# Reordered step plan for the adapter chains and the attention half-steps, with an early Gelu activation and per-chunk register loads on the scalar engine

A Trainium2 kernel in raw Bass, reviewed for correctness before it was run.

## The reference

~~~python
import numpy as np
import jax
import jax.numpy as jnp
def _softmax(x, axis=-1):
    return jax.nn.softmax(x, axis=axis)
def _gelu(x):
    return jax.nn.gelu(x, approximate=True)
def _silu(x):
    return jax.nn.silu(x)
def _sigmoid(x):
    return jax.nn.sigmoid(x)
def _layernorm(x, axis=-1, eps=1e-05):
    m = jnp.mean(x, axis=axis, keepdims=True)
    v = jnp.var(x, axis=axis, keepdims=True)
    return (x - m) / jnp.sqrt(v + eps)
def _scatter_add(tgt, idx, src, axis=0):
    return tgt.at[idx].add(src)
def _segment_sum(src, seg, n):
    return jax.ops.segment_sum(src, seg, n)
kernel_name = 'mk_cond_seq_d4_seqx_r8_6e42ae'
def setup_inputs(seed: int=0):
    np.random.seed(seed)
    _w = jnp.asarray
    def _rec_inputs():
        import jax
        import jax.numpy as jnp
        _rk = jax.random.key(seed)
        x = -1.528e-05 + 0.9999 * jax.random.normal(jax.random.fold_in(_rk, 1), (32, 32, 256), jnp.float32)
        _lenS = 32 - jax.random.randint(jax.random.fold_in(_rk, 7), (32,), 0, max(1, 32 // 4) + 1, jnp.int32)
        _lenS2 = 32 - jax.random.randint(jax.random.fold_in(_rk, 8), (32,), 0, max(1, 32 // 4) + 1, jnp.int32)
        itok_B_1_2 = jax.random.randint(jax.random.fold_in(_rk, 11), (32,), 1, 3, jnp.int32)
        itok_B_17_1546 = jax.random.randint(jax.random.fold_in(_rk, 13), (32,), 17, 1547, jnp.int32)
        return (x, itok_B_1_2, itok_B_17_1546, _lenS)
    x, itok_B_1_2, itok_B_17_1546, _lenS = _rec_inputs()
    def _L0_cond_setup():
        import jax, jax.numpy as jnp
        import numpy as np
        H = 256
        K = 128
        R = 3
        B = 8
        S = 256
        LN_EPS = 1e-05
        key = jax.random.key(seed)
        ks = jax.random.split(key, 8)
        sd_d = 1.0 / np.sqrt(H)
        sd_u = 1.0 / np.sqrt(K)
        return {'role': jax.random.randint(ks[0], (B,), 0, R), 'hidden_states': jax.random.normal(ks[1], (B, S, H), dtype=jnp.float32), 'W_down': jax.random.uniform(ks[2], (R, H, K), jnp.float32, -sd_d, sd_d), 'b_down': jax.random.uniform(ks[3], (R, K), jnp.float32, -sd_d, sd_d), 'W_up': jax.random.uniform(ks[4], (R, K, H), jnp.float32, -sd_u, sd_u), 'b_up': jax.random.uniform(ks[5], (R, H), jnp.float32, -sd_u, sd_u), 'gamma': jnp.ones((R, H), jnp.float32), 'beta': jnp.zeros((R, H), jnp.float32)}
    _L0_cond_all = _L0_cond_setup()
    _L0_cond_in = {k: v for k, v in _L0_cond_all.items() if k in ('W_down', 'b_down', 'W_up', 'b_up', 'gamma', 'beta')}
    del _L0_cond_all
    def _L1_cond_setup():
        import jax, jax.numpy as jnp
        import numpy as np
        B, T, V = (8, 64, 256)
        H = 4 * V
        key = jax.random.key(seed)
        ks = jax.random.split(key, 16)
        s = lambda n: 1.0 / np.sqrt(n)
        inp = {'x': jax.random.uniform(ks[0], (B, T, V), dtype=jnp.float32), 'lens': jax.random.randint(ks[1], (B,), 1, T, dtype=jnp.int64), 'target_codes': jax.random.randint(ks[2], (B,), 0, V, dtype=jnp.int64), 'Wq': jax.random.normal(ks[3], (V, V), jnp.float32) * s(V), 'Wk': jax.random.normal(ks[4], (V, V), jnp.float32) * s(V), 'Wv': jax.random.normal(ks[5], (V, V), jnp.float32) * s(V), 'Wp': jax.random.normal(ks[6], (V, V), jnp.float32) * s(V), 'bp': jnp.zeros((V,), jnp.float32), 'cW1': jax.random.normal(ks[7], (V, H), jnp.float32) * s(V), 'cb1': jnp.zeros((H,), jnp.float32), 'cW2': jax.random.normal(ks[8], (H, V), jnp.float32) * s(H), 'cb2': jnp.zeros((V,), jnp.float32), 'mW1': jax.random.normal(ks[9], (2 * V, H), jnp.float32) * s(2 * V), 'mb1': jnp.zeros((H,), jnp.float32), 'mW2': jax.random.normal(ks[10], (H, V), jnp.float32) * s(H), 'mb2': jnp.zeros((V,), jnp.float32)}
        return inp
    _L1_cond_all = _L1_cond_setup()
    _L1_cond_in = {k: v for k, v in _L1_cond_all.items() if k in ('Wq', 'Wk', 'Wv', 'Wp', 'bp', 'cW1', 'cb1', 'cW2', 'cb2', 'mW1', 'mb1', 'mW2', 'mb2')}
    del _L1_cond_all
    def _L2_cond_setup():
        import jax, jax.numpy as jnp
        import numpy as np
        H = 256
        K = 128
        R = 3
        B = 8
        S = 256
        LN_EPS = 1e-05
        key = jax.random.key(seed)
        ks = jax.random.split(key, 8)
        sd_d = 1.0 / np.sqrt(H)
        sd_u = 1.0 / np.sqrt(K)
        return {'role': jax.random.randint(ks[0], (B,), 0, R), 'hidden_states': jax.random.normal(ks[1], (B, S, H), dtype=jnp.float32), 'W_down': jax.random.uniform(ks[2], (R, H, K), jnp.float32, -sd_d, sd_d), 'b_down': jax.random.uniform(ks[3], (R, K), jnp.float32, -sd_d, sd_d), 'W_up': jax.random.uniform(ks[4], (R, K, H), jnp.float32, -sd_u, sd_u), 'b_up': jax.random.uniform(ks[5], (R, H), jnp.float32, -sd_u, sd_u), 'gamma': jnp.ones((R, H), jnp.float32), 'beta': jnp.zeros((R, H), jnp.float32)}
    _L2_cond_all = _L2_cond_setup()
    _L2_cond_in = {k: v for k, v in _L2_cond_all.items() if k in ('W_down', 'b_down', 'W_up', 'b_up', 'gamma', 'beta')}
    del _L2_cond_all
    def _L3_cond_setup():
        import jax, jax.numpy as jnp
        import numpy as np
        B, S, H = (8, 256, 256)
        BN = 128
        E = 3
        LN_EPS = 1e-05
        key = jax.random.key(seed)
        ks = jax.random.split(key, 8)
        stream = jax.random.randint(ks[0], (B,), 0, E, dtype=jnp.int32)
        hidden_states = jax.random.normal(ks[1], (B, S, H), dtype=jnp.float32)
        W_down = jax.random.normal(ks[2], (E, H, BN), dtype=jnp.float32) * 0.02
        b_down = jnp.zeros((E, BN), dtype=jnp.float32)
        W_up = jax.random.normal(ks[3], (E, BN, H), dtype=jnp.float32) * 0.02
        b_up = jnp.zeros((E, H), dtype=jnp.float32)
        ln_w = jnp.ones((E, H), dtype=jnp.float32)
        ln_b = jnp.zeros((E, H), dtype=jnp.float32)
        return {'stream': stream, 'hidden_states': hidden_states, 'W_down': W_down, 'b_down': b_down, 'W_up': W_up, 'b_up': b_up, 'ln_w': ln_w, 'ln_b': ln_b}
    _L3_cond_all = _L3_cond_setup()
    _L3_cond_in = {k: v for k, v in _L3_cond_all.items() if k in ('W_down', 'b_down', 'W_up', 'b_up', 'ln_w', 'ln_b')}
    del _L3_cond_all
    return {'x': x, 'itok_B_1_2': itok_B_1_2, 'itok_B_17_1546': itok_B_17_1546, '_lenS': _lenS, 'L0_cond_W_down': _L0_cond_in['W_down'], 'L0_cond_b_down': _L0_cond_in['b_down'], 'L0_cond_W_up': _L0_cond_in['W_up'], 'L0_cond_b_up': _L0_cond_in['b_up'], 'L0_cond_gamma': _L0_cond_in['gamma'], 'L0_cond_beta': _L0_cond_in['beta'], 'L1_cond_Wq': _L1_cond_in['Wq'], 'L1_cond_Wk': _L1_cond_in['Wk'], 'L1_cond_Wv': _L1_cond_in['Wv'], 'L1_cond_Wp': _L1_cond_in['Wp'], 'L1_cond_bp': _L1_cond_in['bp'], 'L1_cond_cW1': _L1_cond_in['cW1'], 'L1_cond_cb1': _L1_cond_in['cb1'], 'L1_cond_cW2': _L1_cond_in['cW2'], 'L1_cond_cb2': _L1_cond_in['cb2'], 'L1_cond_mW1': _L1_cond_in['mW1'], 'L1_cond_mb1': _L1_cond_in['mb1'], 'L1_cond_mW2': _L1_cond_in['mW2'], 'L1_cond_mb2': _L1_cond_in['mb2'], 'L2_cond_W_down': _L2_cond_in['W_down'], 'L2_cond_b_down': _L2_cond_in['b_down'], 'L2_cond_W_up': _L2_cond_in['W_up'], 'L2_cond_b_up': _L2_cond_in['b_up'], 'L2_cond_gamma': _L2_cond_in['gamma'], 'L2_cond_beta': _L2_cond_in['beta'], 'L3_cond_W_down': _L3_cond_in['W_down'], 'L3_cond_b_down': _L3_cond_in['b_down'], 'L3_cond_W_up': _L3_cond_in['W_up'], 'L3_cond_b_up': _L3_cond_in['b_up'], 'L3_cond_ln_w': _L3_cond_in['ln_w'], 'L3_cond_ln_b': _L3_cond_in['ln_b']}
def reference(x, itok_B_1_2, itok_B_17_1546, _lenS, L0_cond_W_down, L0_cond_b_down, L0_cond_W_up, L0_cond_b_up, L0_cond_gamma, L0_cond_beta, L1_cond_Wq, L1_cond_Wk, L1_cond_Wv, L1_cond_Wp, L1_cond_bp, L1_cond_cW1, L1_cond_cb1, L1_cond_cW2, L1_cond_cb2, L1_cond_mW1, L1_cond_mb1, L1_cond_mW2, L1_cond_mb2, L2_cond_W_down, L2_cond_b_down, L2_cond_W_up, L2_cond_b_up, L2_cond_gamma, L2_cond_beta, L3_cond_W_down, L3_cond_b_down, L3_cond_W_up, L3_cond_b_up, L3_cond_ln_w, L3_cond_ln_b):
    import jax
    import jax.numpy as jnp
    def _L0_cond_ref(role, hidden_states, W_down, b_down, W_up, b_up, gamma, beta):
        import jax, jax.numpy as jnp
        import numpy as np
        H = 256
        K = 128
        R = 3
        B = 8
        S = 256
        LN_EPS = 1e-05
        h = jnp.einsum('bsh,bhk->bsk', hidden_states, W_down[role]) + b_down[role][:, None, :]
        h = jax.nn.gelu(h, approximate=False)
        u = jnp.einsum('bsk,bkh->bsh', h, W_up[role]) + b_up[role][:, None, :]
        y = hidden_states + u
        mean = jnp.mean(y, axis=-1, keepdims=True)
        var = jnp.mean(jnp.square(y - mean), axis=-1, keepdims=True)
        yn = (y - mean) * jax.lax.rsqrt(var + LN_EPS)
        return yn * gamma[role][:, None, :] + beta[role][:, None, :]
    def _L1_cond_ref(x, lens, target_codes, Wq, Wk, Wv, Wp, bp, cW1, cb1, cW2, cb2, mW1, mb1, mW2, mb2):
        import jax, jax.numpy as jnp
        import numpy as np
        B, T, V = (8, 64, 256)
        H = 4 * V
        scale = V ** (-0.5)
        q = x @ Wq
        k = x @ Wk
        v = x @ Wv
        attn = jnp.einsum('btd,bTd->btT', q, k) * scale
        attn = jax.nn.softmax(attn, axis=-1)
        attn_out = jnp.einsum('btT,bTd->btd', attn, v) @ Wp + bp
        target_embed = jax.nn.one_hot(target_codes, V, dtype=x.dtype)[:, None, :]
        cms_out = jax.nn.gelu(attn_out @ cW1 + cb1, approximate=False) @ cW2 + cb2
        cms_out = cms_out + target_embed
        concat = jnp.concatenate([attn_out, cms_out], axis=-1)
        modifier = jax.nn.gelu(concat @ mW1 + mb1, approximate=False) @ mW2 + mb2
        out = jnp.clip(x + cms_out + modifier, 0.0, 1.0)
        return out
    def _L2_cond_ref(role, hidden_states, W_down, b_down, W_up, b_up, gamma, beta):
        import jax, jax.numpy as jnp
        import numpy as np
        H = 256
        K = 128
        R = 3
        B = 8
        S = 256
        LN_EPS = 1e-05
        h = jnp.einsum('bsh,bhk->bsk', hidden_states, W_down[role]) + b_down[role][:, None, :]
        h = jax.nn.gelu(h, approximate=False)
        u = jnp.einsum('bsk,bkh->bsh', h, W_up[role]) + b_up[role][:, None, :]
        y = hidden_states + u
        mean = jnp.mean(y, axis=-1, keepdims=True)
        var = jnp.mean(jnp.square(y - mean), axis=-1, keepdims=True)
        yn = (y - mean) * jax.lax.rsqrt(var + LN_EPS)
        return yn * gamma[role][:, None, :] + beta[role][:, None, :]
    def _L3_cond_ref(stream, hidden_states, W_down, b_down, W_up, b_up, ln_w, ln_b):
        import jax, jax.numpy as jnp
        import numpy as np
        B, S, H = (8, 256, 256)
        BN = 128
        E = 3
        LN_EPS = 1e-05
        Wd = W_down[stream]
        bd = b_down[stream]
        Wu = W_up[stream]
        bu = b_up[stream]
        g = ln_w[stream]
        b = ln_b[stream]
        residual = hidden_states
        h = jnp.einsum('bsh,bhk->bsk', hidden_states, Wd) + bd[:, None, :]
        h = jax.nn.gelu(h, approximate=False)
        h = jnp.einsum('bsk,bkh->bsh', h, Wu) + bu[:, None, :]
        h = residual + h
        mean = jnp.mean(h, axis=-1, keepdims=True)
        var = jnp.mean(jnp.square(h - mean), axis=-1, keepdims=True)
        h = (h - mean) * jax.lax.rsqrt(var + LN_EPS)
        return h * g[:, None, :] + b[:, None, :]
    x = _L0_cond_ref(itok_B_1_2, x, L0_cond_W_down, L0_cond_b_down, L0_cond_W_up, L0_cond_b_up, L0_cond_gamma, L0_cond_beta)
    x = _L1_cond_ref(x, _lenS, itok_B_17_1546, L1_cond_Wq, L1_cond_Wk, L1_cond_Wv, L1_cond_Wp, L1_cond_bp, L1_cond_cW1, L1_cond_cb1, L1_cond_cW2, L1_cond_cb2, L1_cond_mW1, L1_cond_mb1, L1_cond_mW2, L1_cond_mb2)
    x = _L2_cond_ref(itok_B_1_2, x, L2_cond_W_down, L2_cond_b_down, L2_cond_W_up, L2_cond_b_up, L2_cond_gamma, L2_cond_beta)
    x = _L3_cond_ref(itok_B_1_2, x, L3_cond_W_down, L3_cond_b_down, L3_cond_W_up, L3_cond_b_up, L3_cond_ln_w, L3_cond_ln_b)
    return x
_drawn_inputs = setup_inputs
def setup_inputs(seed=0):
    import zlib
    import numpy as np
    out = dict(_drawn_inputs(seed))
    spreads = {'L0_cond_gamma': (1.0, 0.2),
     'L0_cond_beta': (0.0, 0.1),
     'L1_cond_bp': (0.0, 0.1),
     'L1_cond_cb1': (0.0, 0.1),
     'L1_cond_cb2': (0.0, 0.1),
     'L1_cond_mb1': (0.0, 0.1),
     'L1_cond_mb2': (0.0, 0.1),
     'L2_cond_gamma': (1.0, 0.2),
     'L2_cond_beta': (0.0, 0.1),
     'L3_cond_b_down': (0.0, 0.68),
     'L3_cond_b_up': (0.0, 0.1),
     'L3_cond_ln_w': (1.0, 0.2),
     'L3_cond_ln_b': (0.0, 0.1)}
    factors = {'L0_cond_b_down': 3.024}
    for name, (base, spread) in spreads.items():
        noise = np.random.default_rng([zlib.crc32(name.encode()), seed]).standard_normal(out[name].shape)
        drawn = base * np.exp(spread * noise) if base else spread * noise
        out[name] = jnp.asarray(drawn.astype(out[name].dtype))
    for name, factor in factors.items():
        out[name] = (out[name] * factor).astype(out[name].dtype)
    return out
~~~

## The kernel before

This version passed the check below.

Parts that the change does not touch are left out, as marked.

~~~python
from contextlib import ExitStack
import concourse.bass as bass
from concourse import mybir
F32 = mybir.dt.float32
F32R = mybir.dt.float32r
I32 = mybir.dt.int32
U32 = mybir.dt.uint32
ALU = mybir.AluOpType
ACT = mybir.ActivationFunctionType
X_AXIS = mybir.AxisListType.X
P = 128
B, S, D = 32, 32, 256
N = B * S
R = 3
KD = D // P
HID = 4 * D
JT = HID // P
HALF = N // 2
G = HALF // P
WB = P // S
CHUNKS = (B + R * (WB - 1)) // WB
POS = B + WB
LN_EPS = 1e-5
SCALE = float(D) ** -0.5
BD, GAMMA0, BETA0, GAMMA2, BETA2 = (0, 1, 2), 3, 5, 7, 9
PER_ROLE = 11
BP = PER_ROLE * R
CB1, CB2 = BP + KD, BP + KD + JT
MB1, MB2 = CB2 + KD, CB2 + KD + JT
ROWS = MB2 + KD
XSLOTS, YSLOTS, WSLOTS, TSLOTS = 3, 4, 4, 6
PHASES = ((0, HALF), (HALF, HALF), (0, HALF), (HALF, HALF // 2), (HALF + HALF // 2, HALF // 2))
DVE_PIECES = 2
STAGE = 3
def plan():
    steps = [("fold_transpose", 0), ("order",), ("fold_transpose", 1), ("fold", 0), ("vectors",)]
    def ticks(stages, t, lo, hi):
        for name, late in stages:
            c = lo + t - late
            if lo <= c < hi:
                steps.append((name[:-1], int(name[-1]), c))
    first = (("center0", 3), ("up0", 2), ("down0", 1), ("turn0", 4), ("load0", 0))
    last = (("center2", 2), ("up2", 1), ("turn2", 3), ("down2", 0), ("load2", -1), ("up3", 5), ("finish3", 6), ("down3", 4))
    def tick0(t):
        ticks(first, t, 0, CHUNKS)
    for t in range(10):
        tick0(t)
        if t in (2, 5):
            steps.append(("weights", (2, 5).index(t)))
        if t == 3:
            steps.append(("fold", 1))
    steps.extend([("tokens", 0), ("project", 0)])
    tick0(10)
    steps.extend([("scores", 0)])
    tick0(11)
    tick0(12)
    steps.extend([("mix", 0), ("weights", 2)])
    tick0(13)
    steps.extend([("attend", 0), ("tokens", 1), ("project", 1), ("weights", 3)])
    steps.extend([("hidden", 0, j) for j in range(2)])
    steps.extend([("scores", 1)])
    steps.extend([("hidden", 0, j) for j in range(2, 5)])
    steps.extend([("mix", 1)])
    steps.extend([("hidden", 0, j) for j in range(5, 6)])
    steps.extend([("attend", 1)])
    steps.extend([("hidden", 0, j) for j in range(6, 8)])
    steps.extend([("weights", 4), ("outer", 0, 0), ("weights", 5)])
    for j in range(JT):
        steps.append(("hidden", 1, j))
        if j in (1, 4):
            steps.append(("weights", 6 + (j == 4)))
    steps.extend([("outer", 1, 0), ("weights", 8)])
    for j in range(JT):
        steps.append(("hidden", 2, j))
        if j == 3:
            steps.append(("weights", 9))
    steps.extend([("outer", 2, 0)])
    def with_chain(phase, lo, hi):
        units = [("hidden", phase, j) for j in range(JT)] + [("outer", phase, q) for q in range(4)]
        count = hi - lo + 7
        done = 0
        for n, unit in enumerate(units):
            steps.append(unit)
            while done * len(units) < (n + 1) * count:
                ticks(last, done - 1, lo, hi)
                done += 1
    with_chain(3, 0, 4)
    with_chain(4, 4, 6)
    for t in range(-1, CHUNKS - 6 + 6):
        ticks(last, t, 6, CHUNKS)
    return steps
def build(nc, a, out):
    steps = plan()
    with ExitStack() as ctx:
        at = [(nc.sbuf_base + 31) // 32 * 32]
        def place(name, shape, dt, offset=None):
            size = 4
            for n in shape[1:]:
                size *= n
            size = (size + 31) // 32 * 32
            if offset is None:
                offset = at[0]
                at[0] += size
            return nc.alloc_sbuf_tensor_at(name, shape, dt, offset=offset)
        def sem(name):
            return ctx.enter_context(nc.semaphore(name))
        bank = [ctx.enter_context(nc.psum_tensor(f"bank{b}", [P, 512], F32)) for b in range(8)]
        ident = place("ident", [P, P], F32)
        pos_row = place("pos_row", [P, POS], F32)
        chunk4_row = place("chunk4_row", [P, CHUNKS], F32)
        role_row = place("role_row", [P, R, B], F32)
        four_row = place("four_row", [P, R, 8], F32)
        tok_col = place("tok_col", [P, 1], F32)
        role_in = place("role_in", [P, CHUNKS, R], F32)
        part_col = place("part_col", [P, 1], F32)
        part_col2 = place("part_col2", [P, 1], F32)
        seq_col = place("seq_col", [P, 1], F32)
        seq_from = place("seq_from", [P, WB - 1], F32)
        past = place("past", [P, WB - 1], F32)
        spare_col = place("spare_col", [P, 1], F32)
        tok_spare = place("tok_spare", [P, 1], F32)
        power = place("power", [P, 1], F32)
        roles_i = place("roles_i", [P, B], I32)
        role_col_i = place("role_col_i", [B, 2], I32)
        roles = place("roles", [P, B], F32)
        keys = place("keys", [P, B], F32)
        key_col = place("key_col", [B, 1], F32)
        below = place("below", [B, B], F32)
        pos_col = place("pos_col", [B, 1], F32)
        sorts = place("sorts", [B, POS], F32)
        spread = place("spread", [B, 2, P], F32)
        is_role = place("is_role", [P, R, B], F32)
        count = place("count", [P, R], F32)
        more = place("more", [P, R, 8], F32)
        wins = place("wins", [P, R], F32)
        ends4 = place("ends4", [P, 2], F32)
        short = place("short", [P, 2], F32)
        later = place("later", [P, 2, CHUNKS], F32)
        chunk_role = place("chunk_role", [P, CHUNKS], F32)
        start = place("start", [P, CHUNKS], F32)
        end = place("end", [P, CHUNKS], F32)
        start_tok_i = place("start_tok_i", [P, CHUNKS], I32)
        chunk_role_i = place("chunk_role_i", [P, CHUNKS], I32)
        order = place("order", [P, 2, POS], F32)
        reach = place("reach", [P, CHUNKS, POS], F32)
        seq_at = place("seq_at", [P, CHUNKS], F32)
        from_row_i = place("from_row_i", [P, CHUNKS], U32)
        valid = place("valid", [P, CHUNKS], F32)
        row_at = place("row_at", [P, CHUNKS], F32)
        row_at_i = place("row_at_i", [P, CHUNKS], U32)
        role_hot = place("role_hot", [P, CHUNKS, R], F32)
        vec_rows = place("vec_rows", [ROWS, P], F32)
        vecs = place("vecs", [P, ROWS], F32)
        picked = place("picked", [P, PER_ROLE, CHUNKS, R], F32)
        chunk_vecs = place("chunk_vecs", [P, PER_ROLE, CHUNKS], F32)
        target = place("target", [P, KD, POS], F32)
        stage = [place(f"stage{i}", [P, HID], F32) for i in range(STAGE)]
        wdA = [place(f"wdA{i}", [P, KD, P], F32) for i in range(WSLOTS)]
        wuA = [place(f"wuA{i}", [P, D], F32) for i in range(WSLOTS)]
        wdB = [place(f"wdB{i}", [P, KD, P], F32) for i in range(WSLOTS)]
        wuB = [place(f"wuB{i}", [P, D], F32) for i in range(WSLOTS)]
# ... lines 162 to 307 left out
        def half_of(phase):
            lo, width = PHASES[phase]
            return lo // HALF, slice(lo % HALF, lo % HALF + width)
        def rows(w, t):
            return a[w][t * P:(t + 1) * P, :]
# ... lines 313 to 333 left out
        def _(sp):
# ... lines 335 to 352 left out
            def adapter_weights(layer, c):
# ... lines 354 to 363 left out
                sp.dma_start(down[slot][:, :, :],
                             a[down_w[layer]].rearrange("r (k p) n -> r p k n", p=P)[bass.ds(r, 1), :, :, :]
                             .rearrange("r p k n -> (r p) k n")).then_inc(done[slot], 16)
                sp.dma_start(up[slot][:, :],
                             a[up_w[layer]][bass.ds(r, 1), :, :].rearrange("r p n -> (r p) n")).then_inc(done[slot], 16)
            sp.wait_ge(constants, 1)
            for n, w in enumerate(("L0_cond_b_up", "L2_cond_b_up", "L3_cond_b_up")):
                sp.dma_start(bu_rows[32 * n:32 * n + R, :], a[w]).then_inc(bu_in, 16)
            sp.wait_ge(chunks_ready, 1)
            for c in range(CHUNKS):
                role.append(sp.value_load(chunk_role_i[0:1, c:c + 1], min_val=0, max_val=R - 1))
                adapter_weights(0, c)
                if c in (1, 4, 6, 8):
# ... lines 377 to 379 left out
            for c in range(WSLOTS):
                adapter_weights(2, c)
                adapter_weights(3, c)
            for p in range(4, len(pieces)):
                piece(p)
            for c in range(WSLOTS, CHUNKS):
# ... lines 386 to 388 left out
        def _(pe):
            read = [None] * 8
            def take(b, done, value):
                if read[b]:
                    pe.wait_ge(*read[b])
                read[b] = (done, value)
            def split_matmul(dst, w, x, first, last):
                pe.matmul(dst, w[0], x[0], start=first, stop=False)
                pe.matmul(dst, w[0], x[1], start=False, stop=False)
                return pe.matmul(dst, w[1], x[0], start=False, stop=last)
            def vectors():
                pe.wait_ge(constants, 1)
                pe.wait_ge(vectors_in, 12 * 16)
                take(0, vectors_ready, 1)
                pe.transpose(bank[0][:, 0:ROWS], vec_rows[:, :], ident[0:ROWS, 0:ROWS]).then_inc(vectors_ps, 1)
            def find_order():
# ... lines 405 to 410 left out
                mm.then_inc(order_ps, 1)
            def fold_transpose(part):
                pe.wait_ge(constants, 1)
                for n, (slot, half) in ((0, (0, 0)), (1, (0, 1))) if part == 0 else ((2, (1, 0)),):
# ... lines 415 to 420 left out
                    tr.then_inc(wT_ps, 1)
            def fold(n):
                left, right = (("q", "k"), ("v", None))[n]
                take(2 * n + 1, fold_ready, n + 1)
# ... lines 425 to 440 left out
            def down(layer, c):
                b = chain_bank(layer, c)
                if layer == 3:
                    take(b, sumB_ready, c + 1)
                    pe.wait_ge(wB_in[c % WSLOTS], 32 * (c // WSLOTS + 1))
                    pe.wait_ge(zB_ready, c + 1)
                    w, x, done = wdB[c % WSLOTS], zB[c % XSLOTS], downB_ps
                else:
                    i = lane_a(layer, c)
# ... lines 450 to 452 left out
                    pe.wait_ge(xA_ready, i + 1)
                    w, x, done = wdA[i % WSLOTS], xA[i % XSLOTS], downA_ps
                if layer:
                    for m in range(KD):
                        pe.transpose(bank[b][:, m * P:(m + 1) * P], x[:, m, :], ident[:, :])
                for k in range(KD):
                    mm = pe.matmul(bank[b][:, D:D + P], w[:, k, :], x[:, k, :], start=(k == 0), stop=(k == KD - 1))
                mm.then_inc(done, 1)
            def up(layer, c):
                dst = bank[chain_bank(layer, c)][:, 0:D]
                if layer == 3:
                    pe.wait_ge(resB_ready, c + 1)
                    h, w, done = hB[c % XSLOTS], wuB[c % WSLOTS], upB_ps
                else:
                    i = lane_a(layer, c)
                    pe.wait_ge(hA_ready if layer == 0 else resA_ready, c + 1)
                    h, w, done = hA[i % XSLOTS], wuA[i % WSLOTS], upA_ps
                if c == 0 and layer == 0:
                    pe.wait_ge(bu_ready, 1)
                    pe.wait_ge(hot_ready, 1)
                lo = 32 * (0, 2, 3).index(layer)
                pe.matmul(dst, hot[lo:lo + R, c, :], bu[0][lo:lo + R, :], start=True, stop=False)
                pe.matmul(dst, hot[lo:lo + R, c, :], bu[1][lo:lo + R, :], start=False, stop=False)
                pe.matmul(dst, h[:, :], w[:, :], start=False, stop=True).then_inc(done, 1)
            def turn(layer, c):
                b, i = turn_bank(layer, c), lane_a(layer, c)
# ... lines 479 to 483 left out
            def windows_done(h):
                pe.wait_ge(x1_window, KD * (6 if h == 0 else CHUNKS))
            def tokens(h):
                windows_done(h)
                for q in range(2):
                    take(2 + q, tokens_ready, 2 * h + q + 1)
                    for n in range(2):
                        for m in range(KD):
                            lo = h * HALF + (2 * q + n) * P
                            tr = pe.transpose(bank[2 + q][:, n * D + m * P:n * D + (m + 1) * P],
                                              x1T[:, m, lo:lo + P], ident[:, :])
                    tr.then_inc(tokens_ps, 1)
            def pair(w, x, done, read_by, h):
                for m in range(KD):
                    take(m, read_by, KD * h + m + 1)
                    for k in range(KD):
                        mm = split_matmul(bank[m][:, :], [v[:, k, m * P:(m + 1) * P] for v in w],
                                          [v[:, k, :] for v in x], k == 0, k == KD - 1)
                    mm.then_inc(done, 1)
            def project(h):
                pe.wait_ge(fold_ready, 1)
                pe.wait_ge(x1_split, h + 1)
                pair(wqk, x1, project_ps, y_ready, h)
            def scores(h):
                pe.wait_ge(y_ready, KD * (h + 1))
                take(2, dots_copied, h + 1)
# ... lines 510 to 514 left out
                mm.then_inc(scores_ps, 1)
            def mix(h):
                pe.wait_ge(tokens_ready, 2 * (h + 1))
                pe.wait_ge(probs_ready, h + 1)
                for m in range(KD):
# ... lines 520 to 523 left out
                    mm.then_inc(mix_ps, 1)
            def attend(h):
                pe.wait_ge(fold_ready, 2)
                pe.wait_ge(z_ready, KD * (h + 1))
                pair(wvp, z, attend_ps, ao_ready, h)
            def hidden(phase, j):
                (h, cols), n = half_of(phase), phase * JT + j
                b = ring_bank(phase, j)
                take(b, g_high, n + 1)
                if phase < 2:
                    pe.wait_ge(w_ready, KD)
                    pe.wait_ge(ao_ready, KD * (h + 1))
                    w, x = cw1, [(ao[h], k) for k in range(KD)]
                else:
                    pe.wait_ge(w_ready, 8)
                    pe.wait_ge(cms_ready, KD * (h + 1))
                    w, x = mw1, [(ao[h], k) for k in range(KD)] + [(cms[h], k) for k in range(KD)]
                for k, (v, kk) in enumerate(x):
                    mm = split_matmul(bank[b][:, 0:PHASES[phase][1]], [u[:, k, j * P:(j + 1) * P] for u in w],
                                      [u[:, kk, cols] for u in v], k == 0, k == len(x) - 1)
                mm.then_inc(hidden_ps, 1)
            def outer(phase, part):
                w = cw2 if phase < 2 else mw2
                if part == 0:
                    for m in range(KD):
                        if phase < 2:
                            take(m, cms_full_ready, KD * phase + m + 1)
                        else:
                            take(m, x2_sum, KD * (phase - 2) + m + 1)
                    pe.wait_ge(w_ready, 4 if phase < 2 else 10)
                tiles = range(JT) if phase < 3 else range(2 * part, 2 * part + 2)
                width = PHASES[phase][1]
                for k in tiles:
                    pe.wait_ge(g_ready, phase * JT + k + 1)
                    for m in range(KD):
                        mm = split_matmul(bank[m][:, 0:width], [v[:, k, m * P:(m + 1) * P] for v in w],
                                          [v[:, k, 0:width] for v in g], k == 0, k == JT - 1)
                        if k == JT - 1:
                            mm.then_inc(outer_ps, 1)
            do = {"vectors": vectors, "order": find_order, "fold_transpose": fold_transpose, "fold": fold,
                  "load": load, "down": down, "up": up, "turn": turn, "tokens": tokens, "project": project, "scores": scores, "mix": mix, "attend": attend,
                  "hidden": hidden, "outer": outer}
            for name, *args in steps:
                if name in do:
                    do[name](*args)
        @block.scalar
        def _(act):
            act.wait_ge(constants, 2)
            act.wait_ge(ids_in, 48)
            act.copy(spread[:, 0, :], part_col[0:B, :].to_broadcast([B, P]))
            act.copy(spread[:, 1, :], role_col_i[:, 1:2].to_broadcast([B, P])).then_inc(spread_ready, 1)
            for kind, w in enumerate(("L0_cond_b_down", "L2_cond_b_down", "L3_cond_b_down")):
                act.dma_start(vec_rows[R * kind:R * (kind + 1), :], a[w]).then_inc(vectors_in, 16)
            for v, w in ((GAMMA0, "L0_cond_gamma"), (BETA0, "L0_cond_beta"), (GAMMA2, "L2_cond_gamma"),
                         (BETA2, "L2_cond_beta")):
                act.dma_start(vec_rows[R * v:R * (v + KD), :],
                              a[w].rearrange("r (m f) -> (r m) f", f=P)).then_inc(vectors_in, 16)
            first_tok = []
            def vectors():
                act.wait_ge(hot_col_ready, 1)
                act.copy(hot[:, :, :], hot_col[:, :].unsqueeze(2).to_broadcast([P, CHUNKS, P])).then_inc(hot_ready, 1)
                act.wait_ge(chunks_ready, 1)
                for c in range(CHUNKS):
                    first_tok.append(act.value_load(start_tok_i[0:1, c:c + 1], min_val=0, max_val=N))
                act.wait_ge(vectors_ps, 1)
                act.copy(vecs[:, :], bank[0][:, 0:ROWS]).then_inc(vectors_ready, 1)
            def find_order():
                act.wait_ge(order_ps, 1)
                act.copy(order[:, :, :].rearrange("p a b -> p (a b)"), bank[1][:, 0:2 * POS]).then_inc(order_ready, 1)
                for row, w, n in ((BP, "L1_cond_bp", KD), (CB1, "L1_cond_cb1", JT), (CB2, "L1_cond_cb2", KD),
                                  (MB1, "L1_cond_mb1", JT), (MB2, "L1_cond_mb2", KD)):
                    act.dma_start(vec_rows[row:row + n, :], a[w].rearrange("(n p) -> n p", p=P)).then_inc(vectors_in, 16)
            def fold_transpose(part):
                for n, w in ((0, "q"), (1, "k")) if part == 0 else ((2, "v"),):
                    act.wait_ge(wT_ps, n + 1)
                    act.copy(wT[w][:, :, :].rearrange("p t n -> p (t n)"), bank[2 + n][:, :]).then_inc(wT_ready, 1)
            def fold(n):
                act.wait_ge(fold_ps, n + 1)
                act.copy((wqk, wvp)[n][0][:, :, :].rearrange("p k n -> p (k n)"), bank[2 * n + 1][:, :]).then_inc(fold_high, 1)
            def load(layer, c):
                if layer:
                    return
                act.wait_ge(xT_ps, c + 1)
                if c >= XSLOTS:
                    act.wait_ge(downA_ps, c - XSLOTS + 1)
                act.copy(xA[c % XSLOTS][:, :, :].rearrange("p k n -> p (k n)"),
                         bank[chain_bank(0, c)][:, 0:D]).then_inc(xA_ready, 1)
            def down(layer, c):
                src = bank[chain_bank(layer, c)][:, D:D + P]
                if layer == 3:
                    act.wait_ge(downB_ps, c + 1)
                    if c >= XSLOTS:
                        act.wait_ge(upB_ps, c - XSLOTS + 1)
                    if c >= YSLOTS:
                        act.wait_ge(out_done[c % YSLOTS], 16 * (c // YSLOTS))
                    dst, done = hB[c % XSLOTS], None
                else:
                    i = lane_a(layer, c)
                    act.wait_ge(downA_ps, i + 1)
                    if i >= XSLOTS:
                        act.wait_ge(upA_ps, i - XSLOTS + 1)
                    dst, done = hA[i % XSLOTS], hA_ready if layer == 0 else None
                if layer == 0 and c == 0:
                    act.wait_ge(chunk_vecs_ready, 1)
                ins = act.activation(dst[:, :], src, ACT.Gelu, bias=chunk_vecs[:, BD[(0, 2, 3).index(layer)], c:c + 1])
                if done is not None:
                    ins.then_inc(done, 1)
                if layer:
                    i, y, done = (c, yB, resB_ready) if layer == 3 else (lane_a(2, c), yA, resA_ready)
                    if layer == 2:
                        act.wait_ge(normA_T_ps, i - YSLOTS + 1)
                    act.copy(y[i % YSLOTS][:, :], bank[chain_bank(layer, c)][:, 0:D]).then_inc(done, 1)
            def turn0(c):
                act.wait_ge(normA_T_ps, c + 1)
                if c == 0:
                    act.wait_ge(constants, 3)
                else:
                    act.wait_ge(x1_window, KD * c)
                for m in range(KD):
                    src = bank[turn_bank(0, c)][:, m * P:(m + 1) * P]
                    ins = act.activation(x1T[:, m, bass.ds(first_tok[c], P)], src, ACT.Identity,
                                         bias=chunk_vecs[:, BETA0 + m, c:c + 1],
                                         scale=chunk_vecs[:, GAMMA0 + m, c:c + 1])
                    ins.then_inc(x1_window, 1)
            def turn2(c):
                act.wait_ge(normA_T_ps, lane_a(2, c) + 1)
                if c >= XSLOTS:
                    act.wait_ge(downB_ps, c - XSLOTS + 1)
                for m in range(KD):
                    ins = act.activation(zB[c % XSLOTS][:, m, :], bank[turn_bank(2, c)][:, m * P:(m + 1) * P],
                                         ACT.Identity, bias=chunk_vecs[:, BETA2 + m, c:c + 1],
                                         scale=chunk_vecs[:, GAMMA2 + m, c:c + 1])
                ins.then_inc(zB_ready, 1)
            def tokens(h):
                if h:
                    act.wait_ge(mix_ps, KD * h)
                for q in range(2):
                    act.wait_ge(tokens_ps, 2 * h + q + 1)
                    act.copy(x1_tok[:, 2 * q:2 * q + 2, :].rearrange("p g n -> p (g n)"),
                             bank[2 + q][:, :]).then_inc(tokens_ready, 1)
            def project(h):
                if h:
                    act.wait_ge(scores_ps, h)
                for m in range(KD):
                    act.wait_ge(project_ps, KD * h + m + 1)
                    act.copy(y_T[:, m, :], bank[m][:, :]).then_inc(y_ready, 1)
            def scores(h):
                act.wait_ge(dots_ready, h + 1)
                act.activation(weighed[:, :, :].rearrange("p g n -> p (g n)"),
                               dots[:, :, :].rearrange("p g n -> p (g n)"), ACT.Exp, scale=SCALE).then_inc(exp_ready, 1)
            def mix(h):
                if h:
                    act.wait_ge(attend_ps, KD * h)
                for m in range(KD):
                    act.wait_ge(mix_ps, KD * h + m + 1)
                    act.copy(z[0][:, m, :], bank[m][:, :]).then_inc(z_high, 1)
            def attend(h):
                for m in range(KD):
                    act.wait_ge(attend_ps, KD * h + m + 1)
                    act.activation(ao[h][0][:, m, :], bank[m][:, :], ACT.Identity,
                                   bias=vecs[:, BP + m:BP + m + 1]).then_inc(ao_high, 1)
            def hidden(phase, j):
# ... lines 686 to 689 left out
                if n >= 2:
                    act.wait_ge(g_ready, n - 1)
                act.activation(g_full[n % 2][:, 0:width], bank[b][:, 0:width], ACT.Gelu, bias=bias)
                if phase and j == 0:
                    act.wait_ge(outer_ps, KD * phase)
                act.activation(g[0][:, j, 0:width], bank[b][:, 0:width], ACT.Gelu,
                               bias=bias).then_inc(g_high, 1)
            def outer(phase, part):
                if phase < 2:
                    if phase:
                        act.wait_ge(outer_ps, 2 * KD)
                    for m in range(KD):
                        act.wait_ge(cms_full_ready, KD * phase + m + 1)
                        act.copy(cms[phase][0][:, m, :], cms_full[:, m, :]).then_inc(cms_high, 1)
            do = {"vectors": vectors, "order": find_order, "fold_transpose": fold_transpose, "fold": fold,
                  "load": load, "down": down, "turn": lambda layer, c: (turn2 if layer else turn0)(c), "tokens": tokens,
                  "project": project, "scores": scores, "mix": mix, "attend": attend,
                  "hidden": hidden, "outer": outer}
            for name, *args in steps:
                if name in do:
                    do[name](*args)
        @block.vector
        def _(dve):
# ... lines 713 to 717 left out
            def find_windows():
                dve.wait_ge(constants, 2)
                link(dve.tensor_scalar(past[:, :], seq_from[:, :], part_col[:, 0:1], None, ALU.is_le))
                link(dve.tensor_reduce(seq_col[:, :], past[:, :], X_AXIS, ALU.add))
                dve.scalar_tensor_tensor(out=tok_col[:, :], in0=seq_col[:, :], scalar=-float(S), in1=part_col[:, :],
                                         op0=ALU.mult, op1=ALU.add)
                dve.tensor_scalar(tok_spare[:, :], seq_col[:, :], -float(S), -float(N), ALU.mult, ALU.add)
                dve.wait_ge(ids_in, 48)
                link(dve.tensor_scalar(roles[:, :], roles_i[:, :], 0.0, float(R - 1), ALU.max, ALU.min))
                link(dve.tensor_scalar(key_col[:, 0:1], role_col_i[:, 0:1], 0.0, float(R - 1), ALU.max, ALU.min))
                link(dve.tensor_scalar(key_col[:, 0:1], key_col[:, 0:1], float(B), part_col[0:B, :], ALU.mult, ALU.add))
                link(dve.scalar_tensor_tensor(out=keys[:, :], in0=roles[:, :], scalar=float(B),
                                              in1=pos_row[:, 0:B], op0=ALU.mult, op1=ALU.add))
# ... lines 731 to 734 left out
                link(dve.tensor_tensor(is_role[:, :, :], roles[:, :].unsqueeze(1).to_broadcast([P, R, B]),
                                       role_row[:, :, :], ALU.is_equal))
                link(dve.tensor_reduce(count[:, :], is_role[:, :, :], X_AXIS, ALU.add))
                link(dve.tensor_tensor(more[:, :, :], count[:, :].unsqueeze(2).to_broadcast([P, R, 8]),
                                       four_row[:, :, :], ALU.is_gt))
                link(dve.tensor_reduce(wins[:, :], more[:, :, :], X_AXIS, ALU.add))
                dve.tensor_scalar(ends4[:, 0:1], wins[:, 0:1], float(WB), None, ALU.mult)
                dve.scalar_tensor_tensor(out=short[:, :], in0=wins[:, 0:2], scalar=-float(WB),
                                         in1=count[:, 0:2], op0=ALU.mult, op1=ALU.add)
                link(dve.tensor_scalar(ends4[:, 1:2], wins[:, 1:2], wins[:, 0:1], float(WB), ALU.add, ALU.mult))
                link(dve.tensor_tensor(later[:, :, :], chunk4_row[:, :].unsqueeze(1).to_broadcast([P, 2, CHUNKS]),
# ... lines 746 to 758 left out
            def find_order():
                dve.wait_ge(order_ready, 1)
                link(dve.scalar_tensor_tensor(out=reach[:, :, :], in0=reach[:, :, :], scalar=seq_col[:, 0:1],
                                              in1=order[:, 0, :].unsqueeze(1).to_broadcast([P, CHUNKS, POS]),
                                              op0=ALU.is_equal, op1=ALU.mult))
                link(dve.tensor_reduce(seq_at[:, :], reach[:, :, :], X_AXIS, ALU.add))
                dve.tensor_scalar(from_row_i[:, :], seq_at[:, :], float(S), tok_col[:, 0:1],
                                  ALU.mult, ALU.add).then_inc(rows_in_ready, 1)
                link(dve.tensor_scalar(end[:, :], later[:, 0, :], count[:, 1:2], count[:, 0:1], ALU.mult, ALU.add))
                link(dve.scalar_tensor_tensor(out=end[:, :], in0=later[:, 1, :], scalar=count[:, 2:3],
                                              in1=end[:, :], op0=ALU.mult, op1=ALU.add))
                dve.scalar_tensor_tensor(out=valid[:, :], in0=start[:, :], scalar=seq_col[:, 0:1], in1=end[:, :],
# ... lines 771 to 773 left out
                dve.tensor_scalar(row_at_i[:, :], row_at[:, :], spare_col[:, 0:1], None, ALU.add).then_inc(rows_ready, 1)
            def vectors():
                dve.wait_ge(bu_in, 48)
                dve.tensor_copy(bu[0][0:2 * 32 + R, :], bu_rows[0:2 * 32 + R, :]).then_inc(bu_high, 1)
# ... lines 778 to 791 left out
                for m in range(KD):
                    ins = dve.tensor_scalar(target[:, m, :], order[:, 1, :], (part_col, part_col2)[m][:, 0:1],
                                            vecs[:, CB2 + m:CB2 + m + 1], ALU.is_equal, ALU.add)
                ins.then_inc(target_ready, 1)
            def fold(n):
                dve.wait_ge(fold_high, n + 1)
                w = (wqk, wvp)[n]
                dve.tensor_tensor(w[1][:, :, :].rearrange("p k n -> p (k n)"), bank[2 * n + 1][:, :],
                                  w[0][:, :, :].rearrange("p k n -> p (k n)").bitcast(F32),
                                  ALU.subtract).then_inc(fold_ready, 1)
            def weights(p):
                slot, fill = filling(p)
                _, view, parts = pieces[p]
# ... lines 805 to 810 left out
                if p < DVE_PIECES:
                    dve.wait_ge(w_high, p + 1)
                    dve.tensor_tensor(parts[1], view(slot), parts[0].bitcast(F32), ALU.subtract).then_inc(w_ready, 1)
            def moments(y, x, st, mv, k, bank_ap, done, summed, n):
                dve.tensor_tensor(y, bank_ap, x, ALU.add).then_inc(summed, 1)
                dve.wait_ge(summed, n + 1)
                link(dve.bn_stats(st[:, k, :], y))
                dve.bn_aggr(mv[:, k, :], st[:, k, :]).then_inc(done, 1)
            first_tok, role = [], []
            def load(layer, c):
# ... lines 821 to 824 left out
                dve.wait_ge(downA_ps, i - XSLOTS + 1)
                dve.tensor_copy(xA[i % XSLOTS][:, :, :], x1T[:, :, bass.ds(first_tok[c], P)]).then_inc(xA_ready, 1)
            def up(layer, c):
                if layer == 3:
# ... lines 829 to 847 left out
            def finish(layer, c):
# ... lines 849 to 856 left out
                dve.scalar_tensor_tensor(out=yB[k][:, :], in0=yB[k][:, :], scalar=rstdB[:, k, 1:2],
                                         in1=table["beta3"][:, bass.ds(r, 1), :].rearrange("p r n -> p (r n)"),
                                         op0=ALU.mult, op1=ALU.add).then_inc(out_ready, 1)
            def project(h):
                dve.wait_ge(x1_window, KD * (6 if h == 0 else CHUNKS))
                if h:
# ... lines 863 to 865 left out
                dve.tensor_tensor(x1[1][:, :, :], src, x1[0][:, :, :].bitcast(F32), ALU.subtract).then_inc(x1_split, 1)
            def scores(h):
                dve.wait_ge(scores_ps, h + 1)
                for q in range(WB):
# ... lines 870 to 875 left out
                dve.tensor_tensor(dots[:, :, :], dots[:, :, :], peak[:, :].unsqueeze(2).to_broadcast([P, G, S]),
                                  ALU.subtract).then_inc(dots_ready, 1)
            def mix(h):
                dve.wait_ge(exp_ready, h + 1)
                link(dve.tensor_reduce(total[:, :], weighed[:, :, :], X_AXIS, ALU.add))
# ... lines 881 to 891 left out
                for m in range(KD):
                    dve.wait_ge(z_high, KD * h + m + 1)
                    dve.tensor_tensor(z[1][:, m, :], bank[m][:, :], z[0][:, m, :].bitcast(F32),
                                      ALU.subtract).then_inc(z_ready, 1)
            def attend(h):
                for m in range(KD):
                    dve.wait_ge(ao_high, KD * h + m + 1)
# ... lines 899 to 910 left out
            def outer(phase, part):
# ... lines 912 to 929 left out
                else:
                    lo, width = PHASES[phase]
                    dve.wait_ge(sum_ready, KD * (lo // HALF + 1))
                    for m in range(KD):
                        dve.wait_ge(outer_ps, KD * phase + m + 1)
# ... lines 935 to 949 left out
        def _(pool):
# ... lines 951 to 973 left out
            pool.memset(probs_T[:, :, :], 0.0).then_inc(constants, 1)
            def weights(p):
                if p < DVE_PIECES:
                    return
# ... lines 978 to 990 left out
            def find_order():
                pool.wait_ge(rows_in_ready, 1)
                for c in range(TSLOTS):
                    gather(c)
            def rstd(var, mv, k, ready, n, done):
                pool.wait_ge(ready, n)
                link(pool.tensor_scalar(var[:, k, 0:1], mv[:, k, 1:2], LN_EPS, None, ALU.add))
                pool.tensor_tensor(var[:, k, 1:2], var[:, k, 0:1], power[:, :], ALU.pow).then_inc(done, 1)
            def up(layer, c):
                if layer == 3:
# ... lines 1001 to 1025 left out
            for k in range(YSLOTS):
                pool.wait_ge(out_done[k], 16 * len(range(k, CHUNKS, YSLOTS)))
def kernel(**inputs):
    import numpy as np
# ... lines 1030 to 1033 left out
    for name, value in inputs.items():
# ... lines 1035 to 1038 left out
        aps[name] = nc.dram_tensor(f"in_{name}", v.shape, mybir.dt.from_np(v.dtype), kind="ExternalInput").ap()
    out = nc.dram_tensor("out", (B, S, D), F32, kind="ExternalOutput").ap()
# ... lines 1041 to 1043 left out
~~~

## The change

The change shortens the software pipeline of both adapter chains. Within a tick, each stage now follows its producer more closely, so the first chain drains in 12 ticks instead of 14, and the last chain is split into half-ticks placed ahead of the hidden and outer units. The second half's token transposes and projection move ahead of the first half's mix and attend, to give the tensor engine work while the softmax runs. A Gelu on a scratch column brings the activation table in early, and the scalar engine reads each chunk's first token during that chunk's load instead of all at once.

~~~diff
--- before.py
+++ after.py
@@ -32,32 +32,32 @@
 PHASES = ((0, HALF), (HALF, HALF), (0, HALF), (HALF, HALF // 2), (HALF + HALF // 2, HALF // 2))
 DVE_PIECES = 2
 STAGE = 3
 def plan():
-    steps = [("fold_transpose", 0), ("order",), ("fold_transpose", 1), ("fold", 0), ("vectors",)]
+    steps = [("order",), ("fold_transpose", 0), ("fold_transpose", 1), ("fold", 0), ("vectors",)]
     def ticks(stages, t, lo, hi):
         for name, late in stages:
             c = lo + t - late
             if lo <= c < hi:
                 steps.append((name[:-1], int(name[-1]), c))
-    first = (("center0", 3), ("up0", 2), ("down0", 1), ("turn0", 4), ("load0", 0))
-    last = (("center2", 2), ("up2", 1), ("turn2", 3), ("down2", 0), ("load2", -1), ("up3", 5), ("finish3", 6), ("down3", 4))
+    first = (("load0", 0), ("center0", 2), ("up0", 1), ("down0", 0), ("turn0", 2))
+    last_a = (("load2", 0), ("down2", 0), ("down3", 2), ("center2", 1), ("finish3", 3))
+    last_b = (("turn2", 1), ("up2", 0), ("up3", 2))
     def tick0(t):
         ticks(first, t, 0, CHUNKS)
-    for t in range(10):
+    for t in range(8):
         tick0(t)
         if t in (2, 5):
             steps.append(("weights", (2, 5).index(t)))
-        if t == 3:
+        if t == 1:
             steps.append(("fold", 1))
     steps.extend([("tokens", 0), ("project", 0)])
+    tick0(8)
+    tick0(9)
+    steps.extend([("scores", 0)])
     tick0(10)
-    steps.extend([("scores", 0)])
     tick0(11)
-    tick0(12)
-    steps.extend([("mix", 0), ("weights", 2)])
-    tick0(13)
-    steps.extend([("attend", 0), ("tokens", 1), ("project", 1), ("weights", 3)])
+    steps.extend([("weights", 2), ("tokens", 1), ("project", 1), ("mix", 0), ("attend", 0), ("weights", 3)])
     steps.extend([("hidden", 0, j) for j in range(2)])
     steps.extend([("scores", 1)])
     steps.extend([("hidden", 0, j) for j in range(2, 5)])
     steps.extend([("mix", 1)])
@@ -76,19 +76,19 @@
             steps.append(("weights", 9))
     steps.extend([("outer", 2, 0)])
     def with_chain(phase, lo, hi):
         units = [("hidden", phase, j) for j in range(JT)] + [("outer", phase, q) for q in range(4)]
-        count = hi - lo + 7
+        halves = 2 * (hi - lo + 3)
         done = 0
         for n, unit in enumerate(units):
+            while done * len(units) < (n + 1) * halves:
+                ticks((last_a, last_b)[done % 2], done // 2, lo, hi)
+                done += 1
             steps.append(unit)
-            while done * len(units) < (n + 1) * count:
-                ticks(last, done - 1, lo, hi)
-                done += 1
     with_chain(3, 0, 4)
     with_chain(4, 4, 6)
-    for t in range(-1, CHUNKS - 6 + 6):
-        ticks(last, t, 6, CHUNKS)
+    for t in range(CHUNKS - 6 + 3):
+        ticks(last_a + last_b, t, 6, CHUNKS)
     return steps
 def build(nc, a, out):
     steps = plan()
     with ExitStack() as ctx:
@@ -112,8 +112,9 @@
         four_row = place("four_row", [P, R, 8], F32)
         tok_col = place("tok_col", [P, 1], F32)
         role_in = place("role_in", [P, CHUNKS, R], F32)
         part_col = place("part_col", [P, 1], F32)
+        gelu_first = place("gelu_first", [P, 1], F32)
         part_col2 = place("part_col2", [P, 1], F32)
         seq_col = place("seq_col", [P, 1], F32)
         seq_from = place("seq_from", [P, WB - 1], F32)
         past = place("past", [P, WB - 1], F32)
@@ -568,8 +569,9 @@
                     do[name](*args)
         @block.scalar
         def _(act):
             act.wait_ge(constants, 2)
+            act.activation(gelu_first[:, :], part_col[:, :], ACT.Gelu)
             act.wait_ge(ids_in, 48)
             act.copy(spread[:, 0, :], part_col[0:B, :].to_broadcast([B, P]))
             act.copy(spread[:, 1, :], role_col_i[:, 1:2].to_broadcast([B, P])).then_inc(spread_ready, 1)
             for kind, w in enumerate(("L0_cond_b_down", "L2_cond_b_down", "L3_cond_b_down")):
@@ -582,10 +584,8 @@
             def vectors():
                 act.wait_ge(hot_col_ready, 1)
                 act.copy(hot[:, :, :], hot_col[:, :].unsqueeze(2).to_broadcast([P, CHUNKS, P])).then_inc(hot_ready, 1)
                 act.wait_ge(chunks_ready, 1)
-                for c in range(CHUNKS):
-                    first_tok.append(act.value_load(start_tok_i[0:1, c:c + 1], min_val=0, max_val=N))
                 act.wait_ge(vectors_ps, 1)
                 act.copy(vecs[:, :], bank[0][:, 0:ROWS]).then_inc(vectors_ready, 1)
             def find_order():
                 act.wait_ge(order_ps, 1)
@@ -607,8 +607,9 @@
                 if c >= XSLOTS:
                     act.wait_ge(downA_ps, c - XSLOTS + 1)
                 act.copy(xA[c % XSLOTS][:, :, :].rearrange("p k n -> p (k n)"),
                          bank[chain_bank(0, c)][:, 0:D]).then_inc(xA_ready, 1)
+                first_tok.append(act.value_load(start_tok_i[0:1, c:c + 1], min_val=0, max_val=N))
             def down(layer, c):
                 src = bank[chain_bank(layer, c)][:, D:D + P]
                 if layer == 3:
                     act.wait_ge(downB_ps, c + 1)
~~~

## The check

The check is the build for the chip, then a run in the instruction-level simulator with its race detector on. The run must end, and the outputs must be finite and agree with the reference within bounds. The ways it can end:

A. it passes
B. a data race: two accesses to the same memory (SBUF, PSUM or DRAM) that nothing orders, a PSUM bank conflict among them
C. a semaphore race: a wait that different increments can meet, or an increment or clear that is not ordered with a wait and can change what the wait sees
D. deadlock or hang: instructions wait on each other for ever, whether the build finds the cycle, the simulator stops, or the run times out
E. NaN or inf turns up in an output or on the way
F. wrong values: finite, but they differ from the reference by more than the check allows
G. a read of memory that was never written or still holds another tile's data, or an access out of bounds
H. the build refuses the kernel: no space, an operand or instruction that the hardware rules do not allow, or a check of the builder such as low-precision accumulation
I. the chip stops the program with an error

## The review, before the run

PE, ACT, DVE and Pool walk the same `steps` list in order, so a reorder is safe only if no engine waits on work that sits behind its own wait. PSUM reuse is guarded by `take`, which follows PE program order. SBUF reuse is guarded by explicit waits.

**Least trusted: `("tokens", 1), ("project", 1), ("mix", 0), ("attend", 0)`.** Before, `mix 0` and `attend 0` came ahead of `tokens 1`. The engine bodies for these steps are unchanged.

- ACT `tokens(1)` opens with `if h: act.wait_ge(mix_ps, KD * h)`, that is `mix_ps >= 2`. It protects `x1_tok`, which PE `mix(0)` reads as this half's tokens and `tokens(1)` overwrites. `mix_ps` is incremented only by PE `mix`, so ACT stops here until PE finishes `mix(0)`.
- PE `tokens(1)` needs `x1_window >= 20`, which ACT `turn0(9)` in tick 11 has supplied. Banks 2 and 3 can be retaken, since `scores(0)` and the earlier copies are done. PE passes.
- PE `project(1)` calls `pair(wqk, x1, project_ps, y_ready, 1)`. `take(0, y_ready, 3)` and `take(1, y_ready, 4)` wait on the previous users, which have drained. It fills banks 0 and 1 and leaves `read[0] = (y_ready, 3)` and `read[1] = (y_ready, 4)`.
- PE `mix(0)` finds `tokens_ready >= 2` met. `probs_ready >= 1` can be met, because ACT `scores(0)` is already past. Its output is also `bank[m]`: ACT reads `bank[m]` into `z[0]`, and DVE subtracts from `bank[m]`. Its `take` lies in omitted lines, but retaking bank 0 must wait for `y_ready >= 3`.
- `y_ready` stands at 2 after `project(0)`. Value 3 comes only from ACT `project(1)`, which follows ACT `tokens(1)`.

The cycle is therefore: ACT `tokens(1)` waits for `mix_ps` 2, PE `mix(0)` waits for `y_ready` 3, and ACT `project(1)` is queued behind ACT `tokens(1)`. DVE and Pool cannot break it, because neither increments either semaphore. If the omitted lines had no `take`, PE would overwrite bank 0 before ACT copied it. The helper's use everywhere else makes that unlikely.

**First chain, ticks 0 to 11.** Per tick, PE runs load(t), up(t-1), down(t), turn(t-2), and ACT runs load(t), down(t), turn0(t-2).
- PE up(t-1) needs ACT down(t-1) from the previous tick. PE down(t) needs ACT load(t) from the same tick. No cycle.
- The `xA` and `hA` slot waits (`downA_ps`, `upA_ps` with `XSLOTS`) are unchanged and point to earlier ticks.
- After ticks 0 to 7, `turn0` has reached c = 5, so `x1_window` reaches 12. That is exactly what `windows_done(0)` and DVE `project(0)` ask for.
- `turn0(9)` and `center0(9)` fall in tick 11, so nothing is dropped.

**Prologue.** `order` now precedes `fold_transpose 0`. The last five vector DMAs still come from ACT `find_order`, ahead of `vectors`, so `12 * 16` is reachable.

**`first_tok`.** ACT waits for `chunks_ready` in `vectors`, ahead of every load. Layer 0 appends once per chunk in order, two ticks before `turn0(c)` indexes it. Safe.

**`gelu_first`.** `part_col` is complete at `constants >= 2`, as DVE `find_windows` already relies on. The output is never read. The default bias is already used by the Exp. It costs 32 bytes per partition. Total SBUF use is not visible, so a small space risk remains.

**Last chain.** `halves` is 14, 10 and an unsplit 7-tick tail. `finish3` at lateness 3 reaches the last chunk in each. `down3(t-2)` follows `turn2(t-2)` from the previous tick's second half. No new cycle found.

**Numerics.** The arithmetic is unchanged.

Chances: A 3%, B 3%, C 1%, D 90%, E 0.5%, F 0.5%, G 0.5%, H 1%, I 0.5%.

Forecast: D.

## The result

The version deadlocked.

~~~text
DeadlockException: Deadlock detected!
simulate(): machine quiescent with 55 timeline(s) still parked — deadlock:
  core 0 I-2165: parked on SemWait { wait: SyncWait { sync_type: semaphore, id: 182, ant_name: Some("mix_ps"), wait_mode: sem_ge_imm, wait_value: Some(2), wait_reg: None }, receive_overhead_ns: 4 }
  core 0 I-2713: parked on SemWait { wait: SyncWait { sync_type: semaphore, id: 183, ant_name: Some("z_high"), wait_mode: sem_ge_imm, wait_value: Some(1), wait_reg: None }, receive_overhead_ns: 7 }
  core 0 I-2715: parked on DeviceAcquire { device: Engine { engine: DVE, component: WAIT_STAGE }, role: OTHER, parts: DeviceParts { mask: 65535, mode: 0 } }
  core 0 I-2717: parked on DeviceAcquire { device: Engine { engine: DVE, component: WAIT_STAGE }, role: OTHER, parts: DeviceParts { mask: 65535, mode: 0 } }
  core 0 I-2719: parked on DeviceAcquire { device: Engine { engine: DVE, component: WAIT_STAGE }, role: OTHER, parts: DeviceParts { mask: 65535, mode: 0 } }
  core 0 I-2721: parked on DeviceAcquire { device: Engine { engine: DVE, component: WAIT_STAGE }, role: OTHER, parts: DeviceParts { mask: 65535, mode: 0 } }
  core 0 I-2723: parked on DeviceAcquire { device: Engine { engine: DVE, component: WAIT_STAGE }, role: OTHER, parts: DeviceParts { mask: 65535, mode: 0 } }
  core 0 I-2725: parked on DeviceAcquire { device: Engine { engine: DVE, component: WAIT_STAGE }, role: OTHER, parts: DeviceParts { mask: 65535, mode: 0 } }
  core 0 I-3501: parked on SemWait { wait: SyncWait { sync_type: semaphore, id: 147, ant_name: Some("w_high"), wait_mode: sem_ge_imm, wait_value: Some(4), wait_reg: None }, receive_overhead_ns: 35 }
  core 0 I-3503: parked on DeviceAcquire { device: Engine { engine: Pool, component: WAIT_STAGE }, role: OTHER, parts: DeviceParts { mask: 65535, mode: 0 } }
  core 0 I-3505: parked on DeviceAcquire { device: Engine { engine: Pool, component: WAIT_STAGE }, role: OTHER, parts: DeviceParts { mask: 65535, mode: 0 } }
  core 0 I-3507: parked on DeviceAcquire { device: Engine { engine: Pool, component: WAIT_STAGE }, role: OTHER, parts: DeviceParts { mask: 65535, mode: 0 } }
  core 0 I-3509: parked on DeviceAcquire { device: Engine { engine: Pool, component: WAIT_STAGE }, role: OTHER, parts: DeviceParts { mask: 65535, mode: 0 } }
  core 0 I-3511: parked on DeviceAcquire { device: Engine { engine: Pool, component: WAIT_STAGE }, role: OTHER, parts: DeviceParts { mask: 65535, mode: 0 } }
  core 0 I-3513: parked on DeviceAcquire { device: Engine { engine: Pool, component: WAIT_STAGE }, role: OTHER, parts: DeviceParts { mask: 65535, mode: 0 } }
[cut]
~~~

## The repair

A later version passed the same check. Against the failing version:

~~~diff
--- before.py
+++ after.py
@@ -50,19 +50,19 @@
             steps.append(("weights", (2, 5).index(t)))
         if t == 1:
             steps.append(("fold", 1))
     steps.extend([("tokens", 0), ("project", 0)])
     tick0(8)
     tick0(9)
     steps.extend([("scores", 0)])
     tick0(10)
     tick0(11)
-    steps.extend([("weights", 2), ("tokens", 1), ("project", 1), ("mix", 0), ("attend", 0), ("weights", 3)])
+    steps.extend([("weights", 2), ("project", 1), ("mix", 0), ("tokens", 1), ("attend", 0), ("weights", 3)])
     steps.extend([("hidden", 0, j) for j in range(2)])
     steps.extend([("scores", 1)])
     steps.extend([("hidden", 0, j) for j in range(2, 5)])
     steps.extend([("mix", 1)])
     steps.extend([("hidden", 0, j) for j in range(5, 6)])
     steps.extend([("attend", 1)])
     steps.extend([("hidden", 0, j) for j in range(6, 8)])
     steps.extend([("weights", 4), ("outer", 0, 0), ("weights", 5)])
     for j in range(JT):
~~~

## Why

The fault is one line of `plan()`: `("tokens", 1), ("project", 1), ("mix", 0), ("attend", 0)`. PE and ACT, as printed, walk `steps` in the same order, so this line sets the order inside each of them.

**Code order**
- ACT runs `tokens(1)`, `project(1)`, `mix(0)`. With `h` = 1, `tokens(1)` starts at `act.wait_ge(mix_ps, KD * h)`, which asks for 2.
- PE runs `tokens(1)`, `project(1)`, `mix(0)`. Only `mix` is seen to increment `mix_ps`, once per `m`.
- Between the two stands `project(1)`. PE calls `pair(..., y_ready, 1)`, which executes `take(m, read_by, KD * h + m + 1)`. That records that banks 0 and 1 are free again at `y_ready` 3 and 4.
- ACT reads those banks in `project(1)` with `act.copy(y_T[:, m, :], bank[m][:, :]).then_inc(y_ready, 1)`. This sits behind ACT `tokens(1)`.

After `project(0)`, `y_ready` is 2. PE fills banks 0 and 1 in `project(1)` and then comes to `mix(0)`. Its results also go to `bank[m]`, since ACT and DVE read them there. Retaking bank 0 needs `y_ready` 3, which ACT `project(1)` would give. ACT is still in `tokens(1)` waiting for `mix_ps` 2, so the circle closes.

**What the message shows**
- I-2165 is parked on `mix_ps` with value 2. ACT waits for that value in two places: at the top of `tokens(1)` and at `m` = 1 of `mix(0)`.
- I-2713 is parked on `z_high` with value 1, which in the printed code is DVE `mix(0)` at `m` = 0. Had ACT been at `m` = 1 of `mix(0)`, its first copy would already have raised `z_high` to 1. So ACT is in `tokens(1)`.
- DVE comes to `mix(0)` after its own `project(1)`, so `x1_split` has been raised for the second half and does not hold PE.
- The instructions on the DVE and Pool WAIT_STAGE are queued behind parked ones. Pool's wait for `w_high` 4 fits `weights` 3, which stands after `attend 0`, so it looks like a consequence. Its lines are left out.

**The repair** changes one line: `("project", 1), ("mix", 0), ("tokens", 1), ("attend", 0)`. ACT now reaches `project(1)` without meeting the `mix_ps` wait and raises `y_ready` to 4. PE can then retake banks 0 and 1 for `mix(0)`. When ACT comes to `tokens(1)`, the `mix(0)` it depends on is already ahead in both orders. This removes the cycle; the wait protecting `x1_tok` stays in place.

The tick lateness, the split of the last chain, `gelu_first` and the moved `first_tok` reads are not in the repair's diff. They passed with it, so they do not cause a deadlock by themselves.

The cycle needed both moves. By the printed lines, `tokens 1`, `mix 0`, `project 1` would also be free of it, because `mix(0)` would find banks 0 and 1 last recorded at `y_ready` 1 and 2 (not run).

**Not settled:** PE's own parked instruction is in the cut part of the message, and four lines of PE `mix` are left out. That PE stands at a `take` for `y_ready` 3 is inferred from the helper's use elsewhere and from the repair.

## On a chip

Yes: the waits are real semaphore instructions in the program, and the cycle follows from each engine's order, so the kernel would hang and the execute would time out. This rests on the code, with the `take` inferred above, and on the Trainium skill's page on debugging hangs, which lists an unsatisfiable set of semaphore waits as a cause of kernel-level hangs.

## The review in hindsight

The review was right, and it placed the cycle where the run found it. The deciding step was reading the unchanged body of ACT `tokens`: "ACT `tokens(1)` opens with `if h: act.wait_ge(mix_ps, KD * h)`, that is `mix_ps >= 2`". It followed this with the `read[0] = (y_ready, 3)` that `project(1)` leaves behind. The tool's `mix_ps` with value 2 is that wait.

It also marked a link it could not read, the `take` in PE `mix`, and said that without it PE would overwrite bank 0 before ACT copied it. The run fits the first reading: without a wait there, PE would have gone on to raise `mix_ps` to 2.

One sentence was firmer than its ground. "DVE and Pool cannot break it, because neither increments either semaphore" was stated although parts of both engines' code are left out. Nothing in the run contradicts it.

## What to carry to other kernels

When steps of a shared plan are reordered across several in-order engines, list for each moved step the waits in its body on every engine, at its head and inside its loops, buffer-reuse waits included, and find which step raises each one. A wait whose increment comes from a later step stalls its engine there. That becomes a deadlock when a step queued behind the stall must release something the later step needs, such as a PSUM bank. Follow the bank owners and the semaphore values through the new order with real numbers, since the bodies themselves may not have changed at all.
